# A change to a kernel

A Trainium2 kernel in raw Bass. Each change is traced through the code before it is run; then its result is given, and at the end why.

## The inputs

From the reference program:

~~~python
kernel_name = 'mk_conv_seq_d2_conv_nchw128_r4_f4dc82'
~~~

The reference program's inputs, by name, type and shape:

~~~text
x: float32 [32, 32, 16, 16]
L0_conv_ln1_w: float32 [32]
L0_conv_ln2_w: float32 [32]
L0_conv_dw_w: float32 [16, 1, 3, 3]
L0_conv_dw_b: float32 [16]
L0_conv_qkvl_w: float32 [32, 16, 1, 1]
L0_conv_qkvl_b: float32 [32]
L0_conv_fc1_w: float32 [128, 32, 1, 1]
L0_conv_fc1_b: float32 [128]
L0_conv_pos_w: float32 [128, 1, 3, 3]
L0_conv_pos_b: float32 [128]
L0_conv_fc2_w: float32 [32, 128, 1, 1]
L0_conv_fc2_b: float32 [32]
L1_conv_Wq: float32 [32, 32]
L1_conv_bq: float32 [32]
L1_conv_Wk: float32 [32, 32]
L1_conv_bk: float32 [32]
L1_conv_Wv: float32 [32, 32]
L1_conv_bv: float32 [32]
~~~

## The kernel

This version passes the check below. Parts that the changes do not touch are left out, as marked.

~~~python
from contextlib import ExitStack
import concourse.bass as bass
from concourse import mybir
ALU = mybir.AluOpType
ACT = mybir.ActivationFunctionType
F32 = mybir.dt.float32
AX_X = mybir.AxisListType.X
P = 128
C = 32
G = P // C
B = 32
SIDE = 16
NPIX = SIDE * SIDE
HALVES = 2
SLOTS = B // G
CHUNKS = SLOTS // 2
BANK = 512
C2, C4 = C // 2, C // 4
HID = 128
ROW = SIDE + 1
ROWS = SIDE + 2
IMAGE = ROWS * ROW
INNER = ROW + 1
CLASSES = 4
POOLED = NPIX // 4
QK = 2 * G * C4
LN_EPS = 1e-5
PROBS = 2
TAPS = [(dy, dx) for dy in (-1, 0, 1) for dx in (-1, 0, 1)]
CENTRE = 4
TAP_ORDER = [4, 0, 1, 2, 3, 5, 6, 7, 8]
LOW = (0, 1, 2, 3)
HIGH = (4, 5, 6, 7)
def columns(sizes):
    at, out = 0, {}
    for name, n in sizes:
        out[name] = (at, at + n)
        at += n
    return out, at
FIRST_COLS, FIRST_N = columns([("centre", C), ("mean", C), ("ln1_w", 1), ("ln2_w", 1)])
SECOND_COLS, SECOND_N = columns([
# ... lines 42 to 44 left out
THIRD_COLS, THIRD_N = columns([
    ("fc1_w", HID), ("fc1_b", 1), ("taps", 9 * C), ("pos_b", G), ("fc2_w", C), ("fc2_rot", G * C),
    ("fc2_b", 1), ("wq", C), ("wk", C), ("wv", P), ("bq", 1), ("bk", 1), ("bv", P),
])
def quadrant(q):
    return slice(C * q, C * (q + 1))
def rotated(g, t):
    return (g + t) % G
def build(nc, x_in, first_in, second_in, third_in, out):
    with ExitStack() as ctx:
        def sb(name, shape):
            return ctx.enter_context(nc.sbuf_tensor(name, shape, F32))
        def sem(name):
            return ctx.enter_context(nc.semaphore(name))
        ps = ctx.enter_context(nc.psum_tensor("ps", [P, 8, BANK], F32))
# ... lines 60 to 65 left out
        hpad = sb("hpad", [P, (SLOTS * G + 1) * IMAGE])
        parity = sb("parity", [P, CHUNKS, CLASSES * P])
        swapped = sb("swapped", [P, CHUNKS, BANK])
        rstd = sb("rstd", [P, CHUNKS, BANK])
# ... lines 70 to 78 left out
        res1 = sb("res1", [P, CHUNKS, BANK])
        m = sb("m", [P, CHUNKS, BANK])
        acc = sb("acc", [P, 2 * G, BANK])
        X = sb("X", [P, CHUNKS, BANK])
        v_tok = sb("v_tok", [P, SLOTS, 2 * P])
        prob = sb("prob", [P, PROBS * G, 2 * NPIX])
        smax = sb("smax", [P, SLOTS, 2 * G])
        row_sum = sb("row_sum", [P, SLOTS, 2 * G])
        row_inv = sb("row_inv", [P, SLOTS, 2 * G])
        def c1(name):
            return first[:, FIRST_COLS[name][0]:FIRST_COLS[name][1]]
        def c2(name):
            return second[:, SECOND_COLS[name][0]:SECOND_COLS[name][1]]
        def c3(name):
            return third[:, THIRD_COLS[name][0]:THIRD_COLS[name][1]]
        def slot(buf, s):
            return buf[:, s // 2, (s % 2) * NPIX:(s % 2 + 1) * NPIX]
        def slots(ap):
            return ap.rearrange("p (t n) -> p t n", n=NPIX)
        def in_rows(ap):
            return ap.rearrange("p (y s) -> p y s", s=SIDE)
        def padded(buf, first, n, tap):
            dy, dx = TAPS[tap]
            off = first * IMAGE + INNER + dy * ROW + dx
            return buf[:, off:off + n * IMAGE].rearrange("p (i y s) -> p i y s", i=n, s=ROW)[:, :, 0:SIDE, 0:SIDE]
        def h_first(k, g):
            return (G * k + g) * 2
        def two(banks):
            lo, hi = banks
            return ps[:, lo:hi + 1:hi - lo, :]
        def pair(banks, k):
            return two(banks[2 * (k % 2):2 * (k % 2) + 2])[:, :, 0:NPIX]
        def acc_buf(k, g):
            return acc[:, G * (k % 2) + g, :]
        x_loaded = [sem(f"x_loaded{k}") for k in range(CHUNKS)]
# ... lines 114 to 125 left out
        attn_conv, attn_gelu, mixed, res1_ready = (
            sem("attn_conv"), sem("attn_gelu"), sem("mixed"), sem("res1_ready"))
        fc1_done, hid_gelu, conv_done, conv_gelu, fc2_done, X_ready = (
            sem("fc1_done"), sem("hid_gelu"), sem("conv_done"), sem("conv_gelu"), sem("fc2_done"), sem("X_ready"))
        q_proj, k_proj, q_ready, k_ready, v_proj, v_ready = (
            sem("q_proj"), sem("k_proj"), sem("q_ready"), sem("k_ready"), sem("v_proj"), sem("v_ready"))
        scores_done, max_ready, exp_done, v_scaled, av_done, y_ready, stored = (
            sem("scores_done"), sem("max_ready"), sem("exp_done"), sem("v_scaled"), sem("av_done"),
            sem("y_ready"), sem("stored"))
        dve_chain = sem("dve_chain")
        block = ctx.enter_context(nc.Block())
        @block.sync
        def _(sp):
            def load(k):
                sp.dma_start(x[:, k, :], x_in[:, k * BANK:(k + 1) * BANK]).then_inc(x_loaded[k], 16)
            load(0)
            load(1)
            sp.dma_start(second[:, :], second_in).then_inc(second_loaded, 16)
            load(2)
            load(3)
            sp.dma_start(third[:, :], third_in).then_inc(third_loaded, 16)
            for k in range(CHUNKS):
                sp.wait_ge(y_ready, 2 * k + 2)
                sp.dma_start(out[:, k * BANK:(k + 1) * BANK], m[:, k, :]).then_inc(stored, 16)
            sp.wait_ge(stored, 16 * CHUNKS)
        @block.gpsimd
        def _(pool):
            def zero_border(buf, n, zeroed):
                rows = buf[:, 0:n * IMAGE].rearrange("p (i y s) -> p i y s", i=n, s=ROW)
                below = buf[:, IMAGE - ROW:IMAGE - ROW + n * IMAGE].rearrange("p (i c) -> p i c", i=n)
                pool.memset(buf[:, 0:ROW], 0.0).then_inc(zeroed, 1)
                pool.memset(below[:, :, 0:2 * ROW], 0.0).then_inc(zeroed, 1)
                pool.memset(rows[:, :, 1:SIDE + 1, 0:1], 0.0).then_inc(zeroed, 1)
            pool.memset(eps_col[:, :], LN_EPS).then_inc(eps_set, 1)
            zero_border(npad, SLOTS, attn_border_zeroed)
            pool.memset(kf[:, :, :], 0.0).then_inc(kf_zeroed, 1)
            pool.memset(att_blocks[:, :, :], 0.0).then_inc(blocks_zeroed, 1)
            pool.wait_ge(second_loaded, 16)
            pool.tensor_copy(mix_w[:, :, :], c2("keep").unsqueeze(1).to_broadcast([P, SLOTS, C])
                             ).then_inc(mix_preset, 1)
            zero_border(hpad, SLOTS * G, mlp_border_zeroed)
        @block.tensor
        def _(pe):
            def centre(ln, k, banks):
                for t in range(2):
                    s = 2 * k + t
                    for g in range(G):
                        last = pe.matmul(ps[quadrant(rotated(g, s)), banks[s % 4], 0:NPIX], c1("centre")[quadrant(g), :],
                                         slot((x, res1)[ln], s)[quadrant(g), :], start=True, stop=True)
                last.then_inc(centred[ln], 1)
            def variance(ln, k, banks):
                pe.wait_ge(squared[ln], k + 1)
                for t in range(2):
                    s = 2 * k + t
                    for g in range(G):
                        q = rotated(g, s)
                        last = pe.matmul(ps[quadrant(g), banks[s % 4], 0:NPIX], c1("mean")[quadrant(q), :],
                                         slot(swapped, s)[quadrant(q), :], start=True, stop=True)
                last.then_inc(var_ready[ln], 1)
            def qk(H, bank):
                for a in range(2):
                    k = 2 * H + a
                    pe.wait_ge(parity_split, CLASSES * (k + 1))
                    for cl in range(CLASSES):
                        at = (a * CLASSES + cl) * QK
                        last = pe.matmul(ps[:, bank, at:at + QK], parity[:, k, cl * P:(cl + 1) * P],
                                         c2("qk_w"), start=True, stop=True)
                last.then_inc(qk_proj, 1)
            def attn_conv_taps(H, lo, hi, banks):
                for i in range(lo, hi):
                    tap = TAP_ORDER[i]
                    for t in range(G):
                        s = G * H + t
                        for g in range(G):
                            last = pe.matmul(ps[quadrant(rotated(g, s)), banks[t], 0:NPIX],
                                             c2("attn_taps")[quadrant(g), tap * C:(tap + 1) * C],
                                             padded(npad[quadrant(g), :], s, 1, tap),
                                             start=i == 0, stop=i == 8)
                if hi == 9:
                    last.then_inc(attn_conv, 1)
            def pool_queries(H, bank):
                pe.wait_ge(qk_gelu, H + 1)
                q_cols = qk_tok[:, H, :].rearrange("p (a k w d) -> p a k w d", a=2, k=CLASSES, w=2)
                for cl in range(CLASSES):
                    last = pe.matmul(ps[:, bank, 0:QK], c2("pool")[:, cl * P:(cl + 1) * P],
                                     q_cols[:, :, cl, 0, :], start=cl == 0, stop=cl == CLASSES - 1)
                last.then_inc(q_pooled, 1)
            def channel_scores(H, banks):
                pe.wait_ge(k_pooled, H + 1)
                pe.wait_ge(q_scaled, H + 1)
                for half in range(2):
                    rows = slice(POOLED * half, POOLED * (half + 1))
                    for a in range(2):
                        for g in range(G):
                            q = rotated(g, 2 * a + half)
                            last = pe.matmul(ps[quadrant(q), banks[half], a * C4:(a + 1) * C4],
                                             kf[rows, 2 * H + a, quadrant(g)],
                                             qf[rows, 2 * H + a, g * C4:(g + 1) * C4], start=True, stop=True)
                last.then_inc(att_scores, 1)
            def turn(H, bank):
                pe.wait_ge(att_placed, H + 1)
                for t in range(G):
                    for q in range(G):
                        last = pe.matmul(ps[quadrant(q), bank, t * C4:(t + 1) * C4],
                                         att_blocks[quadrant(q), H, t * C:(t + 1) * C],
                                         c2("ident")[quadrant(q), :], start=True, stop=True)
                last.then_inc(att_turned, 1)
            def mix(H, banks):
                pe.wait_ge(mix_ready, H + 1)
                pe.wait_ge(attn_gelu, 2 * H + 2)
                for t in range(G):
                    s = G * H + t
                    for g in range(G):
                        q = rotated(g, s)
                        last = pe.matmul(ps[quadrant(g), banks[t], 0:NPIX], mix_w[quadrant(q), s, :],
                                         slot(swapped, s)[quadrant(q), :],
                                         start=True, stop=True)
                last.then_inc(mixed, 1)
            def fc1(k, g, bank):
                pe.matmul(ps[:, bank, :], c3("fc1_w")[quadrant(g), :], m[quadrant(g), k, :],
                          start=True, stop=True).then_inc(fc1_done, 1)
            def fc1_all(k, banks):
                pe.wait_ge(normed[1], k + 1)
                for g in range(G):
                    fc1(k, g, banks[g])
            def conv_taps(k, lo, hi, banks):
                for i in range(lo, hi):
                    tap = TAP_ORDER[i]
                    for g in range(G):
                        for r in range(G):
                            last = pe.matmul(ps[quadrant(rotated(r, g)), banks[g], :],
                                             c3("taps")[quadrant(r), tap * C:(tap + 1) * C],
                                             padded(hpad[quadrant(r), :], h_first(k, g), 2, tap), start=i == 0, stop=i == 8)
                if hi == 9:
                    last.then_inc(conv_done, 1)
            def fc2_hidden(k, bank):
                for g in range(G):
                    pe.matmul(ps[quadrant(g), bank, :], c3("fc2_w"), padded(hpad, h_first(k, g), 2, CENTRE),
                              start=True, stop=False)
            def fc2_conv(k, bank):
                for g in range(G):
                    pe.wait_ge(conv_gelu, G * k + g + 1)
                    last = pe.matmul(ps[quadrant(g), bank, :], c3("fc2_rot")[:, g * C:(g + 1) * C], acc_buf(k, g),
                                     start=False, stop=True)
                last.then_inc(fc2_done, 1)
            def project(w, k, banks):
                for t in range(2):
                    for g in range(G):
                        last = pe.matmul(ps[quadrant(rotated(g, 2 * k + t)), banks[t], 0:NPIX],
                                         c3(w)[quadrant(g), :], slot(X, 2 * k + t)[quadrant(g), :],
                                         start=True, stop=True)
                return last
            def queries(k, banks):
                pe.wait_ge(X_ready, k + 1)
                project("wq", k, banks).then_inc(q_proj, 1)
            def keys(k, banks):
                pe.wait_ge(q_ready, k + 1)
                project("wk", k, banks).then_inc(k_proj, 1)
            def values(k, bank):
                pe.wait_ge(X_ready, k + 1)
                for t in range(2):
                    for jt in range(2):
                        at = (2 * t + jt) * P
                        last = pe.matmul(ps[:, bank, at:at + P], X[:, k, at:at + P], c3("wv"), start=True, stop=True)
                last.then_inc(v_proj, 1)
            def scores(s, quadrants, banks):
                for jt in range(2):
                    for q in quadrants:
                        last = pe.matmul(ps[:, banks[q], jt * NPIX:(jt + 1) * NPIX],
                                         slot(swapped, s)[quadrant(q), jt * P:(jt + 1) * P],
                                         slot(rstd, s)[quadrant(q), :], start=True, stop=True)
                last.then_inc(scores_done, 1)
            def weighted_values(s, bank):
                pe.wait_ge(v_scaled, s + 1)
                for jt in range(2):
                    for g in range(G):
                        at = jt * P + g * C
                        last = pe.matmul(ps[quadrant(g), bank, 0:NPIX], v_tok[:, s, at:at + C],
                                         prob[:, G * (s % PROBS) + g, jt * NPIX:(jt + 1) * NPIX],
                                         start=jt == 0, stop=jt == 1)
                last.then_inc(av_done, 1)
            pe.wait_ge(first_loaded, 16)
            pe.wait_ge(x_loaded[0], 16)
            centre(0, 0, LOW)
            pe.wait_ge(x_loaded[1], 16)
# ... lines 311 to 355 left out
            pe.wait_ge(hid_gelu, 2)
            conv_taps(0, 0, 1, LOW)
            pe.wait_ge(attn_gelu, 4)
            fc1_all(1, HIGH)
            conv_taps(0, 1, 3, LOW)
            pe.wait_ge(hid_gelu, 4)
            mix(1, HIGH)
            conv_taps(0, 3, 4, LOW)
            pe.wait_ge(res1_ready, 3)
            centre(1, 2, HIGH)
            conv_taps(0, 4, 5, LOW)
            pe.wait_ge(res1_ready, 4)
            centre(1, 3, HIGH)
            conv_taps(0, 5, 6, LOW)
            variance(1, 2, HIGH)
            variance(1, 3, HIGH)
            conv_taps(0, 6, 9, LOW)
            pe.wait_ge(log_ready[1], 4)
            conv_taps(1, 0, 3, HIGH)
            pe.wait_ge(conv_gelu, 1)
            fc2_hidden(0, 0)
            pe.wait_ge(normed[1], 3)
            pe.wait_ge(conv_gelu, 4)
            fc1(2, 0, 2)
            fc1(2, 1, 3)
            fc2_conv(0, 0)
            conv_taps(1, 3, 4, HIGH)
            pe.wait_ge(hid_gelu, 5)
            fc1(2, 2, 2)
            fc1(2, 3, 3)
            queries(0, (0, 1))
            conv_taps(1, 4, 5, HIGH)
            pe.wait_ge(hid_gelu, 6)
            values(0, 3)
            keys(0, (0, 1))
            conv_taps(1, 5, 6, HIGH)
            pe.wait_ge(k_ready, 1)
            pe.wait_ge(v_ready, 1)
            scores(0, range(G), LOW)
            conv_taps(1, 6, 8, HIGH)
            pe.wait_ge(exp_done, 2)
            scores(1, (0, 1), LOW)
            conv_taps(1, 8, 9, HIGH)
            pe.wait_ge(exp_done, 4)
            scores(1, (2, 3), LOW)
            pe.wait_ge(exp_done, 5)
            weighted_values(0, 0)
            pe.wait_ge(exp_done, 8)
            pe.wait_ge(y_ready, 1)
            weighted_values(1, 0)
            pe.wait_ge(y_ready, 2)
            conv_taps(2, 0, 2, LOW)
            pe.wait_ge(conv_gelu, 5)
            fc2_hidden(1, 4)
            pe.wait_ge(normed[1], 4)
            pe.wait_ge(conv_gelu, 8)
            fc1(3, 0, 6)
            fc1(3, 1, 7)
            fc2_conv(1, 4)
            conv_taps(2, 2, 3, LOW)
            pe.wait_ge(hid_gelu, 7)
            fc1(3, 2, 6)
            fc1(3, 3, 7)
            queries(1, (4, 5))
            conv_taps(2, 3, 4, LOW)
            pe.wait_ge(hid_gelu, 8)
            values(1, 7)
            keys(1, (4, 5))
            conv_taps(2, 4, 5, LOW)
            pe.wait_ge(k_ready, 2)
            pe.wait_ge(v_ready, 2)
            scores(2, range(G), HIGH)
            conv_taps(2, 5, 7, LOW)
            pe.wait_ge(exp_done, 10)
            scores(3, (0, 1), HIGH)
            conv_taps(2, 7, 8, LOW)
            pe.wait_ge(exp_done, 12)
            scores(3, (2, 3), HIGH)
            conv_taps(2, 8, 9, LOW)
            pe.wait_ge(exp_done, 13)
            weighted_values(2, 4)
            pe.wait_ge(exp_done, 16)
            pe.wait_ge(y_ready, 3)
            weighted_values(3, 4)
            pe.wait_ge(y_ready, 4)
            conv_taps(3, 0, 2, HIGH)
            pe.wait_ge(conv_gelu, 9)
            fc2_hidden(2, 0)
            fc2_conv(2, 0)
            conv_taps(3, 2, 3, HIGH)
            queries(2, (0, 1))
            values(2, 3)
            keys(2, (0, 1))
            conv_taps(3, 3, 4, HIGH)
            pe.wait_ge(k_ready, 3)
            pe.wait_ge(v_ready, 3)
            scores(4, range(G), LOW)
            conv_taps(3, 4, 6, HIGH)
            pe.wait_ge(exp_done, 18)
            scores(5, (0, 1), LOW)
            conv_taps(3, 6, 7, HIGH)
            pe.wait_ge(exp_done, 20)
            scores(5, (2, 3), LOW)
            conv_taps(3, 7, 9, HIGH)
            pe.wait_ge(exp_done, 21)
            weighted_values(4, 0)
            pe.wait_ge(exp_done, 24)
            weighted_values(5, 1)
            pe.wait_ge(conv_gelu, 13)
            fc2_hidden(3, 4)
            fc2_conv(3, 4)
            queries(3, (4, 5))
            values(3, 7)
            keys(3, (4, 5))
            pe.wait_ge(k_ready, 4)
            pe.wait_ge(v_ready, 4)
            scores(6, range(G), HIGH)
            pe.wait_ge(y_ready, 6)
            scores(7, range(G), LOW)
            pe.wait_ge(exp_done, 7 * G)
            weighted_values(6, 4)
            pe.wait_ge(exp_done, 8 * G)
            weighted_values(7, 0)
        @block.scalar
        def _(act):
            def square(ln, k, banks):
                act.wait_ge(centred[ln], k + 1)
                act.activation(slots(swapped[:, k, :]), pair(banks, k), ACT.Square
                               ).then_inc(squared[ln], 1)
            def inverse_root(ln, k, banks):
                act.wait_ge(var_ready[ln], k + 1)
                act.activation(slots(rstd[:, k, :]), pair(banks, k), ACT.Ln, bias=eps_col[:, :]
                               ).then_inc(log_ready[ln], 1)
                act.wait_ge(log_ready[ln], k + 1)
                act.activation(rstd[:, k, :], rstd[:, k, :], ACT.Exp, scale=-0.5).then_inc(rstd_ready[ln], 1)
            def qk_act(H, bank):
                act.wait_ge(qk_proj, H + 1)
                act.activation(qk_tok[:, H, :], ps[:, bank, :], ACT.Gelu).then_inc(qk_gelu, 1)
            def scale_queries(H, bank):
                act.wait_ge(q_pooled, H + 1)
                act.activation(qf[:, 2 * H:2 * H + 2, :], ps[:, bank, 0:QK].rearrange("p (a d) -> p a d", a=2),
                               ACT.Copy, scale=1.0 / 9.0).then_inc(q_scaled, 1)
            def channel_exp(H):
                act.wait_ge(att_shifted, H + 1)
                act.activation(att[:, H, :], att[:, H, :], ACT.Exp).then_inc(att_exp, 1)
            def attn_act(k, banks):
                act.wait_ge(attn_conv, k // 2 + 1)
                act.activation(slots(swapped[:, k, :]), pair(banks, k), ACT.Gelu,
                               bias=c2("attn_b")).then_inc(attn_gelu, 1)
            def hidden(k, g, banks):
                act.wait_ge(fc1_done, G * k + g + 2)
                act.activation(padded(hpad, h_first(k, g), 4, CENTRE),
                               two(banks).rearrange("p g (t y s) -> p (g t) y s", t=2, s=SIDE),
                               ACT.Gelu, bias=c3("fc1_b")).then_inc(hid_gelu, 1)
            def conv_act(k, banks):
                act.wait_ge(conv_done, k + 1)
                if k >= 2:
                    act.wait_ge(fc2_done, k - 1)
                for g in range(G):
                    act.activation(acc_buf(k, g), ps[:, banks[g], :], ACT.Gelu, bias=c3("pos_b")[:, g:g + 1]
                                   ).then_inc(conv_gelu, 1)
            def keys(k, banks):
                act.wait_ge(k_proj, k + 1)
                act.activation(slots(swapped[:, k, :]), two(banks)[:, :, 0:NPIX], ACT.Identity, bias=c3("bk")
                               ).then_inc(k_ready, 1)
            def pixel_exp(s, banks):
                if s >= PROBS:
                    act.wait_ge(av_done, s - PROBS + 1)
                for q in range(G):
                    g = (q - s) % G
                    act.wait_ge(max_ready, G * s + q + 1)
                    for jt in range(2):
                        last = act.activation(prob[:, G * (s % PROBS) + g, jt * NPIX:(jt + 1) * NPIX],
                                              ps[:, banks[q], jt * NPIX:(jt + 1) * NPIX], ACT.Exp,
                                              bias=smax[:, s, 2 * q + jt:2 * q + jt + 1],
                                              accum_out=row_sum[:, s, jt * G + g:jt * G + g + 1])
                    last.then_inc(exp_done, 1)
            exp_tables, gelu_tables = "natural_log_exp_and_others", "gelu_and_others"
            act.dma_start(first[:, :], first_in).then_inc(first_loaded, 16)
# ... lines 535 to 563 left out
            act.wait_ge(mlp_border_zeroed, 3)
            hidden(0, 0, (0, 1))
            hidden(0, 2, (2, 3))
            attn_act(2, HIGH)
            attn_act(3, HIGH)
            hidden(1, 0, (4, 5))
            hidden(1, 2, (6, 7))
            act.preload_act_table_set(exp_tables)
            square(1, 2, HIGH)
            square(1, 3, HIGH)
            inverse_root(1, 2, HIGH)
            inverse_root(1, 3, HIGH)
            act.preload_act_table_set(gelu_tables)
            conv_act(0, LOW)
            hidden(2, 0, (2, 3))
            hidden(2, 2, (2, 3))
            act.preload_act_table_set(exp_tables)
            keys(0, (0, 1))
            pixel_exp(0, LOW)
            pixel_exp(1, LOW)
            act.preload_act_table_set(gelu_tables)
            conv_act(1, HIGH)
            hidden(3, 0, (6, 7))
            hidden(3, 2, (6, 7))
            act.preload_act_table_set(exp_tables)
            keys(1, (4, 5))
            pixel_exp(2, HIGH)
            pixel_exp(3, HIGH)
            act.preload_act_table_set(gelu_tables)
            conv_act(2, LOW)
            act.preload_act_table_set(exp_tables)
            keys(2, (0, 1))
            pixel_exp(4, LOW)
            pixel_exp(5, LOW)
            act.preload_act_table_set(gelu_tables)
            conv_act(3, HIGH)
            act.preload_act_table_set(exp_tables)
            keys(3, (4, 5))
            pixel_exp(6, HIGH)
            pixel_exp(7, LOW)
        @block.vector
        def _(dve):
            count = [0]
            def link(ins):
                count[0] += 1
                ins.then_inc(dve_chain, 1)
                dve.wait_ge(dve_chain, count[0])
            def normalise_input(k):
                dve.wait_ge(rstd_ready[0], k + 1)
                for s in (2 * k, 2 * k + 1):
                    dve.scalar_tensor_tensor(out=padded(npad, s, 1, CENTRE)[:, 0, :, :], in0=in_rows(slot(x, s)),
                                             scalar=c1("ln1_w"), in1=in_rows(slot(rstd, s)),
                                             op0=ALU.mult, op1=ALU.mult).then_inc(normed[0], 1)
            def split_parities(k):
                dve.wait_ge(normed[0], 2 * (k + 1))
                for cl in range(CLASSES):
                    dve.tensor_scalar(parity[:, k, cl * P:(cl + 1) * P].rearrange("p (t i j) -> p t i j", t=2, j=SIDE // 2),
                                      padded(npad, 2 * k, 2, CENTRE)[:, :, cl // 2::2, cl % 2::2],
                                      c2("qk_keep"), c2("qk_one"), ALU.mult, ALU.add).then_inc(parity_split, 1)
            def pool_keys(H):
                dve.wait_ge(qk_gelu, H + 1)
                k_cols = qk_tok[:, H, :].rearrange("p (a k w g d) -> p a w g d k", a=2, k=CLASSES, w=2, g=G)
                for a in range(2):
                    ins = dve.tensor_reduce(
                        kf[:, 2 * H + a, :].rearrange("p (g c) -> p g c", g=G)[:, :, 0:C4],
                        k_cols[:, a, 1, :, :, :], AX_X, ALU.max)
                ins.then_inc(k_pooled, 1)
            def softmax_in(H, banks):
                dve.wait_ge(att_scores, H + 1)
                lo, hi = banks
                raw = ps[:, lo:hi + 1:hi - lo, 0:2 * C4].rearrange("p h (a d) -> p a h d", a=2)
                peak = att_max[:, H, :].rearrange("p (a h) -> p a h", a=2)
                link(dve.tensor_reduce(peak, raw, AX_X, ALU.max))
                dve.tensor_tensor(att[:, H, :].rearrange("p (a h d) -> p a h d", a=2, h=2), raw,
                                  peak.unsqueeze(3).to_broadcast([P, 2, 2, C4]), ALU.subtract
                                  ).then_inc(att_shifted, 1)
            def softmax_out(H):
                dve.wait_ge(att_exp, H + 1)
                e = att[:, H, :].rearrange("p (t d) -> p t d", t=G)
                link(dve.tensor_reduce(att_sum[:, H, :], e, AX_X, ALU.add))
                link(dve.reciprocal(att_inv[:, H, :], att_sum[:, H, :]))
                dve.tensor_tensor(att_blocks[:, H, :].rearrange("p (t c) -> p t c", t=G)[:, :, 0:C4], e,
                                  att_inv[:, H, :].unsqueeze(2).to_broadcast([P, G, C4]), ALU.mult
                                  ).then_inc(att_placed, 1)
            def mix_weights(H, bank):
                dve.wait_ge(att_turned, H + 1)
                dve.tensor_copy(mix_w[:, G * H:G * (H + 1), C - C4:C], ps[:, bank, 0:G * C4].rearrange("p (t d) -> p t d", t=G)
                                ).then_inc(mix_ready, 1)
            def residual(k, banks):
                dve.wait_ge(mixed, k // 2 + 1)
                dve.tensor_tensor(slots(res1[:, k, :]), pair(banks, k), slots(x[:, k, :]), ALU.add
                                  ).then_inc(res1_ready, 1)
            def normalise(k):
                dve.wait_ge(rstd_ready[1], k + 1)
                dve.scalar_tensor_tensor(out=m[:, k, :], in0=res1[:, k, :], scalar=c1("ln2_w"),
                                         in1=rstd[:, k, :], op0=ALU.mult, op1=ALU.mult).then_inc(normed[1], 1)
            def finish_block(k, bank):
                dve.wait_ge(fc2_done, k + 1)
                dve.scalar_tensor_tensor(out=X[:, k, :], in0=ps[:, bank, :], scalar=c3("fc2_b"), in1=res1[:, k, :],
                                         op0=ALU.add, op1=ALU.add).then_inc(X_ready, 1)
            def queries(k, banks):
                dve.wait_ge(q_proj, k + 1)
                dve.tensor_scalar(slots(rstd[:, k, :]), two(banks)[:, :, 0:NPIX], c3("bq"), None, ALU.add
                                  ).then_inc(q_ready, 1)
            def values(k, bank):
                dve.wait_ge(v_proj, k + 1)
                dve.tensor_tensor(v_tok[:, 2 * k:2 * k + 2, :].rearrange("p t (j c) -> p (t j) c", j=2),
                                  ps[:, bank, :].rearrange("p (n c) -> p n c", c=P),
                                  c3("bv").unsqueeze(1).to_broadcast([P, 4, P]), ALU.add).then_inc(v_ready, 1)
            def maxima(s, quadrants, banks, scored):
                dve.wait_ge(scores_done, scored)
                for q in quadrants:
                    dve.tensor_reduce(smax[:, s, 2 * q:2 * q + 2], ps[:, banks[q], :].rearrange("p (j i) -> p j i", j=2),
                                      AX_X, ALU.max, negate=True).then_inc(max_ready, 1)
            def scale_values(s):
                dve.wait_ge(exp_done, G * (s + 1))
                link(dve.reciprocal(row_inv[:, s, :], row_sum[:, s, :]))
                v = v_tok[:, s, :].rearrange("p (n c) -> p n c", c=C)
                dve.tensor_tensor(v, v, row_inv[:, s, :].unsqueeze(2).to_broadcast([P, 2 * G, C]), ALU.mult
                                  ).then_inc(v_scaled, 1)
            def finish(s, bank):
                dve.wait_ge(av_done, s + 1)
                dve.tensor_tensor(slot(m, s), ps[:, bank, 0:NPIX], slot(X, s), ALU.add).then_inc(y_ready, 1)
            dve.wait_ge(first_loaded, 16)
            for k in range(CHUNKS):
                dve.wait_ge(x_loaded[k], 16)
                normalise_input(k)
# ... lines 691 to 704 left out
            softmax_out(1)
            mix_weights(1, 0)
            normalise(0)
            normalise(1)
            residual(2, HIGH)
            residual(3, HIGH)
            normalise(2)
            normalise(3)
            dve.wait_ge(third_loaded, 16)
            finish_block(0, 0)
            queries(0, (0, 1))
            values(0, 3)
            maxima(0, range(G), LOW, 1)
            maxima(1, (0, 1), LOW, 2)
            scale_values(0)
            maxima(1, (2, 3), LOW, 3)
            finish(0, 0)
            scale_values(1)
            finish(1, 0)
            finish_block(1, 4)
            queries(1, (4, 5))
            values(1, 7)
            maxima(2, range(G), HIGH, 4)
            maxima(3, (0, 1), HIGH, 5)
            scale_values(2)
            maxima(3, (2, 3), HIGH, 6)
            finish(2, 4)
            scale_values(3)
            finish(3, 4)
            finish_block(2, 0)
            queries(2, (0, 1))
            values(2, 3)
            maxima(4, range(G), LOW, 7)
            maxima(5, (0, 1), LOW, 8)
            scale_values(4)
            maxima(5, (2, 3), LOW, 9)
            finish(4, 0)
            scale_values(5)
            finish(5, 1)
            finish_block(3, 4)
            queries(3, (4, 5))
            values(3, 7)
            maxima(6, range(G), HIGH, 10)
            maxima(7, range(G), LOW, 11)
            scale_values(6)
            finish(6, 4)
            scale_values(7)
            finish(7, 0)
def kernel(x, L0_conv_ln1_w, L0_conv_ln2_w, L0_conv_dw_w, L0_conv_dw_b, L0_conv_qkvl_w, L0_conv_qkvl_b,
           L0_conv_fc1_w, L0_conv_fc1_b, L0_conv_pos_w, L0_conv_pos_b, L0_conv_fc2_w, L0_conv_fc2_b,
           L1_conv_Wq, L1_conv_bq, L1_conv_Wk, L1_conv_bk, L1_conv_Wv, L1_conv_bv):
    import numpy as np
    import concourse.bacc as bacc
    from concourse.bass_utils import run_bass_kernel_spmd
    f = np.float32
    def arr(a):
        return np.asarray(a)
    def stacked(a):
        return np.tile(arr(a).reshape(C, -1), (G, 1))
    def diagonals(taps):
        n = len(taps)
        out = np.zeros((n, 9, C), f)
        out[np.arange(n), :, np.arange(n) % C] = taps
        return out
    def turned(a):
        a = arr(a).reshape(G, C, -1)
        return np.stack([np.concatenate([a[(q - g) % G] for q in range(G)]) for g in range(G)], 1)
# ... lines 772 to 806 left out
    fc2_w = arr(L0_conv_fc2_w).reshape(C, HID).T
    def side_by_side(cols, n, **parts):
        out = np.zeros((P, n), f)
        for name, (a, b) in cols.items():
            out[:, a:b] = parts[name].reshape(P, b - a)
        return out
# ... lines 813 to 818 left out
    third = side_by_side(THIRD_COLS, THIRD_N, fc1_w=stacked(arr(L0_conv_fc1_w).reshape(HID, C).T),
# ... lines 820 to 823 left out
                         bv=np.broadcast_to(np.tile(arr(L1_conv_bv), G), (P, P)))
# ... lines 825 to 827 left out
    args = [nc.dram_tensor(n, a.shape, F32, kind="ExternalInput").ap() for n, a in arrays.items()]
    args.append(nc.dram_tensor("y", (P, CHUNKS * BANK), F32, kind="ExternalOutput").ap())
# ... lines 830 to 834 left out
~~~

## The check

Each version is built for the chip and then run in the instruction-level simulator with its race detector on. The run must end, and the outputs must be finite and agree with the reference within bounds. A version can fail by a data race, a semaphore race, a deadlock, NaN or inf, wrong values, a read of memory that it has not written, or a refusal by the build. The simulator fills memory that was never written with NaN and refuses most reads of bytes that still belong to an earlier tile. The race detector takes semaphore waits and drains, with what follows from them, as order. Queue order serves between TensorE's matmuls and transposes, except in the row-tile case below; on another engine it does not order a compute instruction's write after an earlier compute instruction's read, whatever the distance. It also counts as data races, when nothing orders them, two engines on one PSUM bank and 32-partition quadrant, reads included; two matmuls from different row tiles of one tiling mode into one bank and quadrant; and two Pool instructions in which different Q7 cores both read or both write the same 16 partitions, the cores being counted from each operand's start partition. A wait on an engine's compute instruction covers its earlier compute instructions. Most reads of SBUF or PSUM bytes last written under another tensor's name are refused, padding included.

## Change 1, to the kernel above

~~~diff
--- before.py
+++ after.py
@@ -144,10 +144,13 @@
             load(2)
             load(3)
             sp.dma_start(third[:, :], third_in).then_inc(third_loaded, 16)
-            for k in range(CHUNKS):
+            for k in range(CHUNKS - 1):
                 sp.wait_ge(y_ready, 2 * k + 2)
                 sp.dma_start(out[:, k * BANK:(k + 1) * BANK], m[:, k, :]).then_inc(stored, 16)
-            sp.wait_ge(stored, 16 * CHUNKS)
+            for s in range(SLOTS - 2, SLOTS):
+                sp.wait_ge(y_ready, s + 1)
+                sp.dma_start(out[:, s * NPIX:(s + 1) * NPIX], slot(m, s)).then_inc(stored, 16)
+            sp.wait_ge(stored, 16 * (CHUNKS + 1))
         @block.gpsimd
         def _(pool):
             def zero_border(buf, n, zeroed):
@@ -262,25 +265,39 @@
                 for g in range(G):
                     pe.matmul(ps[quadrant(g), bank, :], c3("fc2_w"), padded(hpad, h_first(k, g), 2, CENTRE),
                               start=True, stop=False)
+            def fc2_hidden_slots(k, banks):
+                for t in range(2):
+                    for g in range(G):
+                        pe.matmul(ps[quadrant(g), banks[t], 0:NPIX], c3("fc2_w"),
+                                  padded(hpad, h_first(k, g) + t, 1, CENTRE), start=True, stop=False)
+            def fc2_conv_slots(k, banks):
+                for g in range(G):
+                    pe.wait_ge(conv_gelu, G * k + g + 1)
+                    for t in range(2):
+                        ins = pe.matmul(ps[quadrant(g), banks[t], 0:NPIX], c3("fc2_rot")[:, g * C:(g + 1) * C],
+                                        acc_buf(k, g)[:, t * NPIX:(t + 1) * NPIX], start=False, stop=True)
+                        if g == G - 1:
+                            ins.then_inc(fc2_done, 1)
             def fc2_conv(k, bank):
                 for g in range(G):
                     pe.wait_ge(conv_gelu, G * k + g + 1)
                     last = pe.matmul(ps[quadrant(g), bank, :], c3("fc2_rot")[:, g * C:(g + 1) * C], acc_buf(k, g),
                                      start=False, stop=True)
                 last.then_inc(fc2_done, 1)
-            def project(w, k, banks):
-                for t in range(2):
-                    for g in range(G):
-                        last = pe.matmul(ps[quadrant(rotated(g, 2 * k + t)), banks[t], 0:NPIX],
-                                         c3(w)[quadrant(g), :], slot(X, 2 * k + t)[quadrant(g), :],
-                                         start=True, stop=True)
+            def project(w, s, bank):
+                for g in range(G):
+                    last = pe.matmul(ps[quadrant(rotated(g, s)), bank, 0:NPIX],
+                                     c3(w)[quadrant(g), :], slot(X, s)[quadrant(g), :],
+                                     start=True, stop=True)
                 return last
             def queries(k, banks):
                 pe.wait_ge(X_ready, k + 1)
-                project("wq", k, banks).then_inc(q_proj, 1)
+                project("wq", 2 * k, banks[0])
+                project("wq", 2 * k + 1, banks[1]).then_inc(q_proj, 1)
             def keys(k, banks):
                 pe.wait_ge(q_ready, k + 1)
-                project("wk", k, banks).then_inc(k_proj, 1)
+                project("wk", 2 * k, banks[0])
+                project("wk", 2 * k + 1, banks[1]).then_inc(k_proj, 1)
             def values(k, bank):
                 pe.wait_ge(X_ready, k + 1)
                 for t in range(2):
@@ -298,6 +315,8 @@
             def weighted_values(s, bank):
                 pe.wait_ge(v_scaled, s + 1)
                 for jt in range(2):
+                    if s == SLOTS - 1 and jt == 1:
+                        pe.wait_ge(v_scaled, s + 2)
                     for g in range(G):
                         at = jt * P + g * C
                         last = pe.matmul(ps[quadrant(g), bank, 0:NPIX], v_tok[:, s, at:at + C],
@@ -372,22 +391,21 @@
             conv_taps(0, 6, 9, LOW)
             pe.wait_ge(log_ready[1], 4)
             conv_taps(1, 0, 3, HIGH)
-            pe.wait_ge(conv_gelu, 1)
-            fc2_hidden(0, 0)
             pe.wait_ge(normed[1], 3)
-            pe.wait_ge(conv_gelu, 4)
-            fc1(2, 0, 2)
-            fc1(2, 1, 3)
-            fc2_conv(0, 0)
-            conv_taps(1, 3, 4, HIGH)
+            pe.wait_ge(conv_gelu, 2)
+            fc1(2, 0, 0)
+            fc1(2, 1, 1)
+            pe.wait_ge(conv_gelu, 3)
+            fc2_hidden(0, 2)
+            fc2_conv(0, 2)
             pe.wait_ge(hid_gelu, 5)
-            fc1(2, 2, 2)
-            fc1(2, 3, 3)
-            queries(0, (0, 1))
-            conv_taps(1, 4, 5, HIGH)
+            fc1(2, 2, 0)
+            fc1(2, 3, 1)
+            queries(0, (2, 3))
+            conv_taps(1, 3, 5, HIGH)
             pe.wait_ge(hid_gelu, 6)
-            values(0, 3)
-            keys(0, (0, 1))
+            values(0, 0)
+            keys(0, (2, 3))
             conv_taps(1, 5, 6, HIGH)
             pe.wait_ge(k_ready, 1)
             pe.wait_ge(v_ready, 1)
@@ -405,22 +423,21 @@
             weighted_values(1, 0)
             pe.wait_ge(y_ready, 2)
             conv_taps(2, 0, 2, LOW)
-            pe.wait_ge(conv_gelu, 5)
-            fc2_hidden(1, 4)
             pe.wait_ge(normed[1], 4)
-            pe.wait_ge(conv_gelu, 8)
-            fc1(3, 0, 6)
-            fc1(3, 1, 7)
-            fc2_conv(1, 4)
-            conv_taps(2, 2, 3, LOW)
+            pe.wait_ge(conv_gelu, 6)
+            fc1(3, 0, 4)
+            fc1(3, 1, 5)
+            pe.wait_ge(conv_gelu, 7)
+            fc2_hidden(1, 6)
+            fc2_conv(1, 6)
             pe.wait_ge(hid_gelu, 7)
-            fc1(3, 2, 6)
-            fc1(3, 3, 7)
-            queries(1, (4, 5))
-            conv_taps(2, 3, 4, LOW)
+            fc1(3, 2, 4)
+            fc1(3, 3, 5)
+            queries(1, (6, 7))
+            conv_taps(2, 2, 4, LOW)
             pe.wait_ge(hid_gelu, 8)
-            values(1, 7)
-            keys(1, (4, 5))
+            values(1, 4)
+            keys(1, (6, 7))
             conv_taps(2, 4, 5, LOW)
             pe.wait_ge(k_ready, 2)
             pe.wait_ge(v_ready, 2)
@@ -461,21 +478,27 @@
             weighted_values(4, 0)
             pe.wait_ge(exp_done, 24)
             weighted_values(5, 1)
-            pe.wait_ge(conv_gelu, 13)
-            fc2_hidden(3, 4)
-            fc2_conv(3, 4)
-            queries(3, (4, 5))
-            values(3, 7)
-            keys(3, (4, 5))
+            fc2_hidden_slots(3, (2, 3))
+            fc2_conv_slots(3, (2, 3))
+            pe.wait_ge(X_ready, 4)
+            pe.wait_ge(y_ready, 6)
+            project("wq", 6, 0).then_inc(q_proj, 1)
+            project("wk", 6, 1).then_inc(k_proj, 1)
+            pe.wait_ge(X_ready, 5)
+            project("wq", 7, 2).then_inc(q_proj, 1)
+            project("wk", 7, 3).then_inc(k_proj, 1)
+            pe.wait_ge(q_ready, 4)
             pe.wait_ge(k_ready, 4)
+            scores(6, range(G), HIGH)
+            values(3, 0)
+            pe.wait_ge(q_ready, 5)
+            pe.wait_ge(k_ready, 5)
             pe.wait_ge(v_ready, 4)
-            scores(6, range(G), HIGH)
-            pe.wait_ge(y_ready, 6)
             scores(7, range(G), LOW)
             pe.wait_ge(exp_done, 7 * G)
             weighted_values(6, 4)
-            pe.wait_ge(exp_done, 8 * G)
-            weighted_values(7, 0)
+            pe.wait_ge(exp_done, 8 * G - 2)
+            weighted_values(7, 5)
         @block.scalar
         def _(act):
             def square(ln, k, banks):
@@ -518,6 +541,20 @@
                 act.wait_ge(k_proj, k + 1)
                 act.activation(slots(swapped[:, k, :]), two(banks)[:, :, 0:NPIX], ACT.Identity, bias=c3("bk")
                                ).then_inc(k_ready, 1)
+            def key_slot(s, bank):
+                act.wait_ge(k_proj, s - 2)
+                act.activation(slot(swapped, s), ps[:, bank, 0:NPIX], ACT.Identity, bias=c3("bk")).then_inc(k_ready, 1)
+            def pixel_exp_by_tokens(s, banks):
+                act.wait_ge(av_done, s - PROBS + 1)
+                for jt in range(2):
+                    for q in range(G):
+                        g = (q - s) % G
+                        act.wait_ge(max_ready, G * s + q + 1)
+                        last = act.activation(prob[:, G * (s % PROBS) + g, jt * NPIX:(jt + 1) * NPIX],
+                                              ps[:, banks[q], jt * NPIX:(jt + 1) * NPIX], ACT.Exp,
+                                              bias=smax[:, s, 2 * q + jt:2 * q + jt + 1],
+                                              accum_out=row_sum[:, s, jt * G + g:jt * G + g + 1])
+                    last.then_inc(exp_done, 2)
             def pixel_exp(s, banks):
                 if s >= PROBS:
                     act.wait_ge(av_done, s - PROBS + 1)
@@ -575,18 +612,18 @@
             inverse_root(1, 3, HIGH)
             act.preload_act_table_set(gelu_tables)
             conv_act(0, LOW)
-            hidden(2, 0, (2, 3))
-            hidden(2, 2, (2, 3))
+            hidden(2, 0, (0, 1))
+            hidden(2, 2, (0, 1))
             act.preload_act_table_set(exp_tables)
-            keys(0, (0, 1))
+            keys(0, (2, 3))
             pixel_exp(0, LOW)
             pixel_exp(1, LOW)
             act.preload_act_table_set(gelu_tables)
             conv_act(1, HIGH)
-            hidden(3, 0, (6, 7))
-            hidden(3, 2, (6, 7))
+            hidden(3, 0, (4, 5))
+            hidden(3, 2, (4, 5))
             act.preload_act_table_set(exp_tables)
-            keys(1, (4, 5))
+            keys(1, (6, 7))
             pixel_exp(2, HIGH)
             pixel_exp(3, HIGH)
             act.preload_act_table_set(gelu_tables)
@@ -598,9 +635,10 @@
             act.preload_act_table_set(gelu_tables)
             conv_act(3, HIGH)
             act.preload_act_table_set(exp_tables)
-            keys(3, (4, 5))
+            key_slot(6, 1)
+            key_slot(7, 3)
             pixel_exp(6, HIGH)
-            pixel_exp(7, LOW)
+            pixel_exp_by_tokens(7, LOW)
         @block.vector
         def _(dve):
             count = [0]
@@ -665,6 +703,19 @@
                 dve.wait_ge(q_proj, k + 1)
                 dve.tensor_scalar(slots(rstd[:, k, :]), two(banks)[:, :, 0:NPIX], c3("bq"), None, ALU.add
                                   ).then_inc(q_ready, 1)
+            def finish_block_slot(s, bank):
+                dve.wait_ge(fc2_done, s - 2)
+                dve.scalar_tensor_tensor(out=slot(X, s), in0=ps[:, bank, 0:NPIX], scalar=c3("fc2_b"), in1=slot(res1, s),
+                                         op0=ALU.add, op1=ALU.add).then_inc(X_ready, 1)
+            def query_slot(s, bank):
+                dve.wait_ge(q_proj, s - 2)
+                dve.tensor_scalar(slot(rstd, s), ps[:, bank, 0:NPIX], c3("bq"), None, ALU.add).then_inc(q_ready, 1)
+            def scale_values_by_tokens(s, jt):
+                dve.wait_ge(exp_done, G * s + 2 * (jt + 1))
+                link(dve.reciprocal(row_inv[:, s, jt * G:(jt + 1) * G], row_sum[:, s, jt * G:(jt + 1) * G]))
+                v = v_tok[:, s, jt * P:(jt + 1) * P].rearrange("p (n c) -> p n c", c=C)
+                dve.tensor_tensor(v, v, row_inv[:, s, jt * G:(jt + 1) * G].unsqueeze(2).to_broadcast([P, G, C]), ALU.mult
+                                  ).then_inc(v_scaled, 1)
             def values(k, bank):
                 dve.wait_ge(v_proj, k + 1)
                 dve.tensor_tensor(v_tok[:, 2 * k:2 * k + 2, :].rearrange("p t (j c) -> p (t j) c", j=2),
@@ -711,9 +762,9 @@
             normalise(2)
             normalise(3)
             dve.wait_ge(third_loaded, 16)
-            finish_block(0, 0)
-            queries(0, (0, 1))
-            values(0, 3)
+            finish_block(0, 2)
+            queries(0, (2, 3))
+            values(0, 0)
             maxima(0, range(G), LOW, 1)
             maxima(1, (0, 1), LOW, 2)
             scale_values(0)
@@ -721,9 +772,9 @@
             finish(0, 0)
             scale_values(1)
             finish(1, 0)
-            finish_block(1, 4)
-            queries(1, (4, 5))
-            values(1, 7)
+            finish_block(1, 6)
+            queries(1, (6, 7))
+            values(1, 4)
             maxima(2, range(G), HIGH, 4)
             maxima(3, (0, 1), HIGH, 5)
             scale_values(2)
@@ -741,15 +792,19 @@
             finish(4, 0)
             scale_values(5)
             finish(5, 1)
-            finish_block(3, 4)
-            queries(3, (4, 5))
-            values(3, 7)
-            maxima(6, range(G), HIGH, 10)
+            finish_block_slot(6, 2)
+            finish_block_slot(7, 3)
+            query_slot(6, 0)
+            query_slot(7, 2)
+            maxima(6, (0, 1), HIGH, 10)
+            values(3, 0)
+            maxima(6, (2, 3), HIGH, 10)
             maxima(7, range(G), LOW, 11)
             scale_values(6)
             finish(6, 4)
-            scale_values(7)
-            finish(7, 0)
+            scale_values_by_tokens(7, 0)
+            scale_values_by_tokens(7, 1)
+            finish(7, 5)
 def kernel(x, L0_conv_ln1_w, L0_conv_ln2_w, L0_conv_dw_w, L0_conv_dw_b, L0_conv_qkvl_w, L0_conv_qkvl_b,
            L0_conv_fc1_w, L0_conv_fc1_b, L0_conv_pos_w, L0_conv_pos_b, L0_conv_fc2_w, L0_conv_fc2_b,
            L1_conv_Wq, L1_conv_bq, L1_conv_Wk, L1_conv_bk, L1_conv_Wv, L1_conv_bv):
~~~

### Trace

1. Hunks in order.
 - sync: the last store becomes two slot stores; final wait 16*(CHUNKS+1).
 - tensor helpers: `fc2_hidden_slots`, `fc2_conv_slots`; `project` takes one slot; `weighted_values` gains a wait at s=7, jt=1.
 - tensor body, chunks 0 and 1: fc1 moves to banks 0,1 (4,5), fc2 to 2 (6), queries and keys to 2,3 (6,7), values to 0 (4).
 - tensor tail: chunk 3 by slot, banks 0 to 3; `weighted_values(7, 5)`.
 - scalar helpers: `key_slot`, `pixel_exp_by_tokens` (`exp_done` by 2); body banks and tail calls follow.
 - vector helpers: `finish_block_slot`, `query_slot`, `scale_values_by_tokens`; body banks and tail order follow.

2. Stores. Chunks 0..2 wait `y_ready` 2, 4, 6; slots 6, 7 wait 7, 8. Slot 6 writes columns 1536:1792, slot 7 1792:2048, matching chunk 3 halves. Five DMAs give 80 = 16*5. Only the full total is waited on, so no partial count can mislead it.

3. Chunk 0, banks 0 and 1. Does fc1 overwrite conv results still being read? `conv_act(0, LOW)` reads banks 0..3 in order, adding to `conv_gelu`. `pe.wait_ge(conv_gelu, 2)` precedes `fc1(2, 0, 0)` and `fc1(2, 1, 1)`, so both banks are drained. `fc1_done` reaches 10 and `hidden(2, 0, (0, 1))` waits 8+0+2=10. `hid_gelu` 5 is then waited for before `fc1(2, 2, 0)` and `fc1(2, 3, 1)`: row tile 2 follows row tile 0 in bank 0 through a semaphore chain. `hidden(2, 2, (0, 1))` waits 12 and reads the same banks.

4. Chunk 0, banks 2 and 3. `conv_gelu` 3 precedes `fc2_hidden(0, 2)`; ACT may still read bank 3, a different bank. `fc2_conv(0, 2)` waits up to 4, so bank 3 is free afterwards. `finish_block(0, 2)` reads bank 2 and raises `X_ready` to 1, which `queries(0, (2, 3))` waits for. Keys reuse 2,3 only after `q_ready` 1. `values(0, 0)` follows `hid_gelu` 6, the last read of banks 0,1. `scores(0, range(G), LOW)` needs bank 0 (`v_ready` 1), bank 1 (`hid_gelu` 6), banks 2,3 (`k_ready` 1): all waited for. DVE and ACT calls name the same banks as PE.

5. Can chunk 0 deadlock? PE needs `normed[1]` 3 and conv_gelu from `conv_act(0)`, whose input `conv_done` 1 is issued earlier. DVE's normalise(2), (3) precede `finish_block`. The order PE fc1, ACT hidden, PE fc1, DVE finish_block, PE queries has no backward need. Tap pieces 0-3, 3-5, 5-6, 6-8, 8-9 cover chunk 1 once.

6. Chunk 1 mirrors this. `conv_gelu` 6 frees banks 4,5; 7 frees 6; `fc2_conv(1, 6)` waits to 8, freeing 7. `hid_gelu` 7 and 8 separate the fc1 pairs and `values(1, 4)`; queries and keys on 6,7 follow `X_ready` 2 and `q_ready` 2. Chunk 2 taps 0-2, 2-4, 4-5, 5-7, 7-8, 8-9 are complete. `conv_act(2)` waits `fc2_done` 1, `conv_act(3)` 2: both still come from the chunk 0 and 1 calls.

7. Tail fc2. `wait_ge(conv_gelu, 13)` before fc2_hidden is gone; is banks 2,3 reuse safe? They held scores(5), and `exp_done` 24 is waited for before `weighted_values(5, 1)`; the maxima precede each exp through `max_ready`. hpad of chunk 3 was finished at `hid_gelu` 8. Images `h_first(3, g)+t` are the two halves of the old two-image rhs, 256 columns each; `acc_buf` is cut likewise. `fc2_conv_slots` keeps `conv_gelu` 13..16. Each bank's quadrant starts once with start=True, then adds into the same columns. The g=3 matmuls raise `fc2_done` to 4 (bank 2), 5 (bank 3); `finish_block_slot` waits s-2 = 4, 5.

8. Tail projections. `X_ready` becomes 4, 5. Slot 6 uses banks 0,1 after `y_ready` 6, which covers finish(4, 0) and finish(5, 1). DVE issues those before `finish_block_slot(6, 2)`, so no cycle. Slot 7 uses 2,3 after `X_ready` 5, which covers both finish reads. `q_proj` and `k_proj` reach 4, 5; `query_slot` and `key_slot` wait s-2 = 4, 5 with matching banks 0,2 and 1,3.

9. Does `scores(6, range(G), HIGH)` meet unread HIGH data? conv_taps(3) results there were read by conv_act(3), and `conv_gelu` 16 was waited for in step 7. Its inputs wait for `q_ready` 4 and `k_ready` 4; slot 7's writes to rstd and swapped are the other halves. `values(3, 0)` waits only `X_ready` 4 while reading both slots, but the earlier `pe.wait_ge(X_ready, 5)` on PE closes that. Bank 0 was released by `q_ready` 4.

10. `scores(7, range(G), LOW)`: bank 0 by `v_ready` 4, bank 1 by `k_ready` 4, bank 2 by `q_ready` 5, bank 3 by `k_ready` 5. DVE's values(3, 0) sits between two parts of maxima 6, both needing only `scores_done` 10, which PE issues before values. No loop arises. `max_ready` runs 25,26 then 27,28 in quadrant order, as pixel_exp(6) expects. Older readers of rstd and swapped chunk 3 are covered by the PE and normed chains.

11. Token split. After slot 6 `exp_done` is 28; the two groups give 30, 32. `scale_values_by_tokens` waits 28+2=30 and 28+4=32. Row sums sit at jt*G+g, so slices 0:4 and 4:8 match v columns 0:128 and 128:256. Each `max_ready` 29..32 is waited for before its bank is read, and DVE is then on a later bank. The scaled v_tok follows DVE values through `v_ready` 4, scores(7), `scores_done` 11. The reciprocal is linked.

12. `then_inc(exp_done, 2)`: the Trainium skill's overview says compute semaphores increment by 1. Is 2 refused? That page states no builder check, and the arithmetic needs only the sum. This remains a small uncertainty, not settled by any printed line.

13. `weighted_values(7, 5)`: bank 5 held scores(6), drained at `exp_done` 28. `v_scaled` 8 covers jt=0, and `pe.wait_ge(v_scaled, s + 2)` = 9 covers jt=1, whose scaling itself waited for `exp_done` 32, so prob's second half is written. While jt=0 runs, ACT and DVE write the other halves of prob and v_tok. `finish(7, 5)` reads bank 5 after `av_done` 8; finish(6, 4) uses bank 4.

14. Operands: new engine writes are fp32 to SBUF from one PSUM input, partitions start together, and Identity stays under the exp set as `keys` had it. Lines left out lie before the altered parts.

15. Forecast: a pass. The riskiest new access is PE reading half of slot 7's prob and v_tok while the other half is still being made; `pe.wait_ge(v_scaled, s + 2)` closes it. The increment of 2 is the residual doubt.

Verdict before the run: it passes the check (chance of passing: 90 in 100).

### Result

The version passed the check.

## Why change 1 passed

A near version failed with a data race:

~~~text
PsumBankConflict: PSUM bank conflict (core 0): PE WRITE(ps) and the earlier Activation READ(ps) both use PSUM bank 0, partitions 0-31, and nothing orders them: the earlier instruction is Activation instruction #125 and engine PE is only synchronized with Activation instructions through #124.
Prior Instruction I-1827 : ACT Activation wait:S[max_ready]>=29 out=[dt.float32@prob_set+2816:[[4096, 128], [1, 256]], dt.float32@row_sum_set+61:[[64, 128], [1, 1]]] in=[dt.float32@ps_set+256:[[4096, 128], [1, 256]], dt.float32@smax_set+57:[[64, 128], [1, 1]], 1, 0] func=ActivationFunctionType.Exp 
[cut]
~~~

From that version to this one (the hunks that bear on the fault; 5 others are left out):

~~~diff
--- before.py
+++ after.py
@@ -501,5 +499,5 @@
             weighted_values(6, 4)
             pe.wait_ge(exp_done, 8 * G - 2)
-            weighted_values(7, 0)
+            weighted_values(7, 5)
         @block.scalar
         def _(act):
@@ -807,5 +805,5 @@
             scale_values_by_tokens(7, 0)
             scale_values_by_tokens(7, 1)
-            finish(7, 0)
+            finish(7, 5)
 def kernel(x, L0_conv_ln1_w, L0_conv_ln2_w, L0_conv_dw_w, L0_conv_dw_b, L0_conv_qkvl_w, L0_conv_qkvl_b,
            L0_conv_fc1_w, L0_conv_fc1_b, L0_conv_pos_w, L0_conv_pos_b, L0_conv_fc2_w, L0_conv_fc2_b,
~~~

The easiest place to break is the last product. `pixel_exp_by_tokens(7, LOW)` raises `exp_done` by 2 after the four jt=0 exponentials (30) and again after the four jt=1 ones (32). PE waits only `8 * G - 2` = 30, so ACT may still read the jt=1 halves of banks 0 to 3. `weighted_values(7, 5)` keeps this right: bank 5 was last read by `pixel_exp(6, HIGH)`, counted to 28, and PE had already waited `7 * G` = 28.

The near version had `weighted_values(7, 0)` under the same wait. Its message names ACT #125 reading `ps_set+256` with `max_ready`>=29: bank 0, second half, slot 7, q=0, jt=1. The output offsets agree: `prob` (4+1)*512+256 = 2816, `row_sum` 56+4+1 = 61. PE was ordered only through #124, likely the last jt=0 exponential. The PE instruction is not printed; likely it is the first jt=0 matmul into partitions 0-31. `v_scaled` 8 adds nothing, resting on `exp_done` 30.

The deciding rule, in the task's check and the skill's PSUM page, is that two engines on one bank and quadrant need an order even at different addresses. The five other differing hunks are not printed here; the message names bank 0 in slot 7, which the two printed lines replace with bank 5.

The trace in hindsight. The forecast was right. Step 13 decided it: bank 5 drained at `exp_done` 28, with waits `v_scaled` 8 and 9 for the two token halves. Step 15 ranked the `prob`/`v_tok` halves as riskiest, whereas the near run broke on the PSUM bank, which step 13 had closed.

Two false statements, both in step 14. The first is "Lines left out lie before the altered parts". Lines 311 to 355, 535 to 563 and 691 to 704 lie between altered parts, and lines 772 to 834 hold gaps after the last. The second is that the new engine writes are all "from one PSUM input": those of `scale_values_by_tokens` read only SBUF, which breaks no rule. The verdict rested on neither.

The counts recompute: `fc1_done` 10, `fc2_done` 4 and 5, `scores_done` 10 and 11, stores 80. The pass settles step 12's doubt for the build and simulator: an increment of 2 is accepted. A chip was not run.

To carry over. When a consumer's wait is lowered to a partial count so it can start early, check that its output PSUM bank is not among those the producer still reads after that count, even in another half of the bank.
